# A change to a kernel

A Trainium2 kernel in Tile for eight cores. Each change is traced through the code before it is run; then its result is given, and at the end why.

## The inputs

From the reference program:

~~~python
kernel_name = 'mk_recurrent_d2_jaxref_r4_41cfc6'
~~~

The reference program's inputs, by name, type and shape, before any split over the cores:

~~~text
L0_attn_x: bfloat16 [4, 1024, 256]
L0_attn_qkv_w: bfloat16 [256, 768]
L0_attn_qkv_b: bfloat16 [768]
L0_attn_proj_w: bfloat16 [256, 256]
L0_attn_proj_b: bfloat16 [256]
L0_attn_rel_bias: bfloat16 [127, 16]
L0_ffn_w_router: bfloat16 [256, 32]
L0_ffn_w_gate: bfloat16 [32, 256, 256]
L0_ffn_w_up: bfloat16 [32, 256, 256]
L0_ffn_w_down: bfloat16 [32, 256, 256]
L1_attn_Wq: bfloat16 [256, 256]
L1_attn_bq: bfloat16 [256]
L1_attn_Wk: bfloat16 [256, 256]
L1_attn_bk: bfloat16 [256]
L1_attn_Wv: bfloat16 [256, 256]
L1_attn_bv: bfloat16 [256]
L1_ffn_Wg: bfloat16 [256, 8]
L1_ffn_bg: bfloat16 [8]
L1_ffn_W1: bfloat16 [8, 256, 1024]
L1_ffn_b1: bfloat16 [8, 1024]
L1_ffn_W2: bfloat16 [8, 1024, 256]
L1_ffn_b2: bfloat16 [8, 256]
~~~

## The kernel

This version passes the check below.

~~~python
import numpy as np
import ml_dtypes
import concourse.bass as bass
import concourse.tile as tile
from concourse import mybir
F32 = mybir.dt.float32
BF = mybir.dt.bfloat16
U32 = mybir.dt.uint32
AF = mybir.ActivationFunctionType
OP = mybir.AluOpType
AX = mybir.AxisListType
GROUPS = [list(range(8))]
NB = 129
def input_shard_spec():
    ax = ("core_a", "core_b", "hbm")
    return {
        "L0_attn_x": (("core_a", "core_b"), "hbm", None),
        "L0_ffn_w_gate": (ax, None, None),
        "L0_ffn_w_up": (ax, None, None),
        "L0_ffn_w_down": (ax, None, None),
    }
def _consts():
    bf = ml_dtypes.bfloat16
    p = np.arange(128)
    ident = np.eye(128)
    ustrict = (p[:, None] < p[None, :]).astype(np.float64)
    uincl = (p[:, None] <= p[None, :]).astype(np.float64)
    nlow = -(p[:, None] >= p[None, :]).astype(np.float64)
    ones = np.ones((128, 128))
    seg = np.tile((np.arange(128) % 32 != 0)[None, :], (128, 1))
    iorow = np.repeat(np.arange(128)[None, :], 128, 0)
    ca = np.concatenate([ident, ones, iorow], 1).astype(bf)
    cb = np.concatenate([ustrict, uincl, nlow, seg], 1).astype(bf)
    bins = np.array(list(range(1, 128)) + [0, 128])
    e = np.arange(256)
    ang = 2 * np.pi * np.outer(e, bins) / 256
    Fr, Fi = np.cos(ang), -np.sin(ang)
    Fi[:, 127:] = 0
    Fm = np.concatenate([Fr, Fi], 1)
    fwd = Fm.reshape(2, 128, 258).transpose(1, 0, 2)
    wgt = np.where((bins == 0) | (bins == 128), 1.0, 2.0) / 256
    Ir = (np.cos(ang) * wgt).T
    Ii = (-np.sin(ang) * wgt).T[:127]
    inv = np.concatenate([Ir, Ii], 0).reshape(2, 128, 256).transpose(1, 0, 2)
    cf = np.concatenate([fwd.reshape(128, -1), inv.reshape(128, -1)], 1).astype(bf)
    ex = np.arange(32)
    core, e4 = ex // 4, ex % 4
    iota32 = np.tile(1.0 * ex, (128, 1))
    B1 = np.tile(1024.0 * e4 + 128 * core, (128, 1))
    B2 = np.tile(4096.0 + 32 * e4 - 128 - 1024 * e4, (128, 1))
    coef = np.tile(128.0 - 32 * np.arange(4), (128, 1))
    col = np.tile(np.arange(32.0), (128, 1))
    pp = p[:, None].astype(np.float64)
    mh = np.tile(np.array([-0.5] * 4 + [0.5, -1.0, 0, 0]), (128, 1))
    hmask = np.zeros((128, 8))
    for h in range(8):
        hmask[16 * h : 16 * h + 16, h] = 1
    cs = np.concatenate([iota32, B1, B2, coef, col, pp, mh, hmask], 1).astype(np.float32)
    pc = np.zeros((8, 128, 24), np.float32)
    for r in range(8):
        pc[r, :, 0:4] = 4 * r + np.arange(4)
        pc[r, :, 4:12] = np.arange(8) < r
        pc[r, :, 12:20] = (np.arange(8) == r - 1) * (r % 2)
    hsel = np.zeros((16, 16, 64))
    for h in range(16):
        hsel[h, h] = 1
    hsel = hsel.reshape(16, 1024).astype(bf)
    return ca, cb, cf, cs, pc, hsel
class _InOrder:
    def __init__(self, tc, engine):
        self._tc, self._engine = tc, engine
    def __getattr__(self, name):
        fn = getattr(self._engine, name)
        return lambda *a, **k: self._tc.keep_in_program_order(fn(*a, **k))
def kernel(tc, ins, outs):
    nc = tc.nc
    V, S, G, PE = (_InOrder(tc, e) for e in (nc.vector, nc.scalar, nc.gpsimd, nc.tensor))
    SP = nc.sync
    out = outs[0]
    ca_np, cb_np, cf_np, cs_np, pc_np, hsel_np = _consts()
    ca_d = nc.inline_tensor(ca_np, name="ca")
    cb_d = nc.inline_tensor(cb_np, name="cb")
    cf_d = nc.inline_tensor(cf_np, name="cf")
    cs_d = nc.inline_tensor(cs_np, name="cs")
    pc_d = nc.inline_tensor(pc_np, name="pc")
    hsel_d = nc.inline_tensor(hsel_np, name="hsel")
    y_all = nc.dram_tensor("y_all", [5, 8, 128, 256], BF)
    x_all = nc.dram_tensor("x_all", [128, 8, 1024], BF)
    with (
        tc.sbuf_pool(name="sb", bufs=1) as sb,
        tc.sbuf_pool(name="wk", bufs=2) as wk,
        tc.psum_pool(name="pg", bufs=4) as pg,
        tc.psum_pool(name="pb", bufs=2) as pb,
    ):
        def T(name, shape, dt=F32, tag=None):
            return sb.tile(shape, dt, name=name, tag=tag or name)
        def P1(shape=(128, 512), dt=F32):
            return pg.tile(list(shape), dt, name="pg1", tag="pg1")
        def P2(shape=(128, 1024), dt=F32):
            return pb.tile(list(shape), dt, name="pb1", tag="pb1")
        def AG(dst, src, pattern, stream, sizes=None):
            with tc.collective(replica_groups=GROUPS, shared_outs=[dst], sems=1, stream=stream) as cc:
                (recv,) = cc.sems
                inc = cc.remote_dma_broadcast_einops(dst, src, remote_sem=recv, repeat=pattern)
                cc.wait_inc(recv, inc, acquire=[dst])
        x_sb = T("x_sb", [128, 4, 256], BF)
        wr = T("wr", [128, 2, 32], BF)
        ca = T("ca", [128, 384], BF)
        cb = T("cb", [128, 512], BF)
        cs = T("cs", [128, cs_np.shape[1]])
        pc = T("pc", [128, 24])
        xin = ins["L0_attn_x"][:, :, :].rearrange("b (c p) d -> p (b c) d", p=128)
        SP.dma_start(out=x_sb[:], in_=xin)
        nc.scalar.dma_start(out=ca[:], in_=ca_d[:, :])
        SP.dma_start(out=wr[:], in_=ins["L0_ffn_w_router"][:, :].rearrange("(k p) e -> p k e", p=128))
        nc.scalar.dma_start(out=cs[:], in_=cs_d[:, :])
        wqkv = T("wqkv", [128, 2, 768], BF)
        nc.scalar.dma_start(out=wqkv[:], in_=ins["L0_attn_qkv_w"][:, :].rearrange("(k p) e -> p k e", p=128))
        bq6 = T("bq6", [6, 128], BF)
        pid = SP.partition_id()
        SP.dma_start(out=pc[:], in_=pc_d[bass.ds(pid, 1), :, :].rearrange("o p k -> p (o k)"))
        SP.dma_start(out=cb[:], in_=cb_d[:, :])
        SP.dma_start(out=bq6[:], in_=ins["L0_attn_qkv_b"][:].rearrange("(m p) -> m p", p=128))
        relT = T("relT", [64, 64, 16], BF)
        rb = ins["L0_attn_rel_bias"][:, :]
        SP.dma_start(out=relT[:].rearrange("q j h -> q (j h)"), in_=bass.AP(rb.tensor, rb.offset, [[16, 64], [1, 1024]]))
        hsel = T("hsel", [16, 1024], BF)
        SP.dma_start(out=hsel[:], in_=hsel_d[:, :])
        def hold(inst, after, why):
            tc.add_manual_dep(
                inst.ins, after.ins.name, mybir.DependencyInfo(mybir.DependencyClass.Sync, mybir.DependencyReason.DATA), reason=why
            )
        wg = T("wg", [128, 4, 2, 256], BF)
        wu = T("wu", [128, 4, 2, 256], BF)
        wd = T("wd", [128, 4, 2, 256], BF)
        wp = T("wp", [128, 2, 256], BF)
        bp = T("bp", [1, 256], BF)
        cf = T("cf", [128, cf_np.shape[1]], BF)
        fwd = cf[:, 0:516].rearrange("p (k n) -> p k n", k=2)
        inv = cf[:, 516:1028].rearrange("p (k n) -> p k n", k=2)
        whr = T("whr", [128, 3, 2, 256], BF)
        bhr = T("bhr", [3, 256], BF)
        wg1 = T("wg1", [128, 2, 8], BF)
        bg1 = T("bg1", [1, 8], BF)
        b1r = T("b1r", [64, 128], BF)
        b2r = T("b2r", [8, 256], BF)
        W1 = T("W1", [128, 8, 2, 1024], BF)
        W2 = T("W2", [128, 8, 8, 256], BF)
        def load_l0(after):
            for t, n in ((wg, "gate"), (wu, "up"), (wd, "down")):
                i = SP.dma_start(out=t[:].rearrange("p e k f -> p (e k) f"), in_=ins["L0_ffn_w_" + n][:, :, :].rearrange("e (k p) f -> p (e k) f", p=128))
                hold(i, after, "behind the routing exchange")
            i = SP.dma_start(out=wp[:], in_=ins["L0_attn_proj_w"][:, :].rearrange("(k p) e -> p k e", p=128))
            hold(i, after, "behind the routing exchange")
            i = SP.dma_start(out=bp[:], in_=ins["L0_attn_proj_b"][:].unsqueeze(0))
            hold(i, after, "behind the routing exchange")
        def load_l1(after):
            chain = [after, after]
            def ld(o, i):
                d = SP.dma_start(out=o, in_=i)
                hold(d, chain[-2], "two loads in flight")
                chain.append(d)
            ld(cf[:], cf_d[:, :])
            for i, n in enumerate("qkv"):
                ld(whr[:, i], ins["L1_attn_W" + n][:, :].rearrange("(k p) d -> p k d", p=128))
                ld(bhr[i : i + 1, :], ins["L1_attn_b" + n][:].unsqueeze(0))
            ld(wg1[:], ins["L1_ffn_Wg"][:, :].rearrange("(k p) e -> p k e", p=128))
            ld(bg1[:], ins["L1_ffn_bg"][:].unsqueeze(0))
            ld(b1r[:], ins["L1_ffn_b1"][:, :].rearrange("e (t p) -> (e t) p", p=128))
            ld(b2r[:], ins["L1_ffn_b2"][:, :])
            for e in range(8):
                ld(W1[:, e], ins["L1_ffn_W1"][e].rearrange("(k p) f -> p k f", p=128))
                ld(W2[:, e], ins["L1_ffn_W2"][e].rearrange("(t p) d -> p t d", p=128))
        ident, ones, iorow = ca[:, 0:128], ca[:, 128:256], ca[:, 256:384]
        ustr, uinc, nlow, seg = (cb[:, 128 * i : 128 * i + 128] for i in range(4))
        iota32, B1, B2 = cs[:, 0:32], cs[:, 32:64], cs[:, 64:96]
        coef, colv, pv = cs[:, 96:100], cs[:, 100:132], cs[:, 132:133]
        mh, hmask = cs[:, 133:141], cs[:, 141:149]
        myexp, prior, carsel = pc[:, 0:4], pc[:, 4:12], pc[:, 12:20]
        mm, tp = PE.matmul, PE.transpose
        vB = T("vB", [128, 8, 8, 2, 17], BF)
        G.memset(vB[:], 0.0)
        for h2 in range(2):
            G.memset(vB[64 * h2 : 64 * h2 + 64, :, :, h2, 16], 1.0)
        exc = T("exc", [128, 5, 32], BF)
        G.memset(exc[:, 0, :], 0.0)
        bias = T("bias", [64, 16, 64], BF)
        G.tensor_copy(out=bias[:], in_=relT[:, ::-1, :].rearrange("q j h -> q h j"))
        i2 = T("i2", [64, 2, 64], BF)
        for w in range(2):
            G.tensor_copy(out=i2[:, w, :], in_=ident[0:64, 0:64])
        def transpose_all(src, nm, tag=None):
            dst = T(nm, [128, 2, 512], BF, tag=tag)
            for k in range(2):
                pt = P1((128, 1024), BF)
                for c in range(4):
                    tp(out=pt[:, c * 128 : c * 128 + 128], in_=src[:, c, k * 128 : k * 128 + 128], identity=ident)
                (S.copy if k else V.tensor_copy)(out=dst[:, k, :], in_=pt[:, 0:512])
            return dst
        one512 = T("one512", [1, 512], BF)
        V.memset(one512[:], 1.0)
        warm = T("warm", [1, 1])
        S.activation(out=warm[:], in_=one512[:, 0:1], func=AF.Sqrt)
        swp = P1()
        for k in range(2):
            mm(swp[:, 0:32], ones, wr[:, k, :], start=(k == 0), stop=(k == 1))
        ast = T("ast", [128, 4, 6])
        mv1 = T("mv1", [128, 4, 2])
        rs1 = T("rs1", [128, 4])
        for c in range(2):
            V.bn_stats(out=ast[:, c, :], in_=x_sb[:, c, :])
        wcn = T("wcn", [128, 2, 32])
        whl = T("whl", [128, 2, 2, 32], BF)
        for k in range(2):
            V.scalar_tensor_tensor(out=wcn[:, k], in0=swp[:, 0:32], scalar=-1.0 / 256, in1=wr[:, k], op0=OP.mult, op1=OP.add)
        V.tensor_copy(out=whl[:, :, 0, :], in_=wcn[:])
        V.tensor_tensor(out=whl[:, :, 1, :], in0=wcn[:], in1=whl[:, :, 0, :], op=OP.subtract)
        xT = T("xT", [128, 2, 512], BF)
        for k in range(2):
            pt = P1((128, 1024), BF)
            for c in range(4):
                tp(out=pt[:, c * 128 : c * 128 + 128], in_=x_sb[:, c, k * 128 : k * 128 + 128], identity=ident)
            (V.tensor_copy if k == 0 else S.copy)(out=xT[:, k, :], in_=pt[:, 0:512])
        for c in range(2, 4):
            V.bn_stats(out=ast[:, c, :], in_=x_sb[:, c, :])
        for c in range(4):
            V.bn_aggr(out=mv1[:, c, :], in_=ast[:, c, :])
        V.tensor_scalar(rs1[:], mv1[:, :, 1], 1e-5, None, OP.add)
        lgp = P1()
        lg = lgp[:, 0:128].rearrange("p (c e) -> p c e", c=4)
        for c in range(4):
            for k in range(2):
                for a in range(2):
                    mm(lg[:, c, :], xT[:, k, c * 128 : c * 128 + 128], whl[:, k, a, :], start=(k + a == 0), stop=(k + a == 2))
        mx8 = T("mx8", [128, 4, 8])
        ix8 = T("ix8", [128, 4, 8], U32)
        for c in range(4):
            V.max(out=mx8[:, c, :], in_=lg[:, c, :])
        for c in range(4):
            V.max_index(out=ix8[:, c, :], in_max=mx8[:, c, :], in_values=lg[:, c, :])
        pay = T("pay", [128, 4])
        V.tensor_copy(out=pay[:], in_=ix8[:, :, 0])
        ev = T("ev", [128, 8, 4])
        with tc.collective(replica_groups=GROUPS, shared_outs=[ev[:]], sems=1, stream="idx") as cc:
            (recv,) = cc.sems
            inc = cc.remote_dma_broadcast_einops(ev[:], pay[:], remote_sem=recv, repeat="R p f -> S p R f")
            S.activation(out=rs1[:], in_=rs1[:], func=AF.Sqrt)
            V.reciprocal(out=rs1[:], in_=rs1[:])
            xn = T("xn", [128, 4, 256], BF)
            for c in range(4):
                xn_last = V.tensor_scalar(xn[:, c, :], x_sb[:, c, :], mv1[:, c, 0:1], rs1[:, c : c + 1], OP.subtract, OP.mult)
            load_l0(xn_last)
            iox = T("iox", [128, 128, 32], BF)
            for q in range(4):
                S.copy(out=iox[:, :, 8 * q : 8 * q + 8], in_=iorow.unsqueeze(2).to_broadcast([128, 128, 8]))
            B432 = [128, 4, 32]
            oh = T("oh", B432, BF)
            tmp = T("tmp432", B432)
            V.tensor_tensor(
                out=oh[:], in0=iota32.unsqueeze(1).to_broadcast(B432), in1=pay[:].unsqueeze(2).to_broadcast(B432), op=OP.is_equal
            )
            for c in range(4):
                G.tensor_tensor(out=exc[:, c + 1, :], in0=exc[:, c, :], in1=oh[:, c, :], op=OP.add)
            cc.wait_inc(recv, inc, acquire=[ev[:]])
        with tc.collective(replica_groups=GROUPS, shared_outs=[x_all[:, :, :]], sems=1, stream="xall") as cc:
            (recv,) = cc.sems
            inc = cc.remote_dma_broadcast_einops(x_all[:, :, :], xn[:].rearrange("p c d -> p (c d)"), remote_sem=recv, repeat="R p f -> S p R f")
            bcol = T("bcol", [128, 6])
            pt = P1((128, 1024), BF)
            tp(out=pt[:, 0:6], in_=bq6[:], identity=ident[0:6, 0:6])
            V.tensor_scalar(bcol[:, 0:2], pt[:, 0:2], 0.25, None, OP.mult)
            V.tensor_copy(out=bcol[:, 2:6], in_=pt[:, 2:6])
            bvc = T("bvc", [128, 2], BF)
            V.tensor_copy(out=bvc[:], in_=pt[:, 4:6])
            xnT = transpose_all(xn, "xnT")
            qT = T("qT", [128, 2, 512], BF)
            kT = T("kT", [128, 2, 512], BF)
            kM = T("kM", [128, 2, 8, 8, 64], BF)
            def qk(m, o):
                pp_ = P1()
                cc_ = slice(o + m * 128, o + m * 128 + 128)
                for k in range(2):
                    mm(pp_[:], wqkv[:, k, cc_], xnT[:, k, :], start=(k == 0), stop=(k == 1))
                if o == 0:
                    S.activation(out=qT[:, m, :], in_=pp_[:], func=AF.Identity, scale=0.25, bias=bcol[:, m : m + 1])
                else:
                    S.activation(out=kT[:, m, :], in_=pp_[:], func=AF.Identity, bias=bcol[:, 2 + m : 3 + m])
            def kmask(engine, m, hs):
                ks = kT[:, m, :].rearrange("p (w k) -> p w k", w=8)
                for h in hs:
                    if engine is S:
                        S.activation(out=kM[:, m, :, h, :], in_=ks, func=AF.Copy, scale=hmask[:, h : h + 1])
                    else:
                        engine.tensor_scalar(kM[:, m, :, h, :], ks, hmask[:, h : h + 1], None, OP.mult)
            qk(0, 256)
            E3 = [128, 4, 32]
            evf = ev[:].rearrange("p r c -> p (r c)")
            MB = T("MB", [128, 2, 4, 32], BF)
            M = T("M", E3, BF)
            V.tensor_tensor(
                out=M[:], in0=evf.unsqueeze(1).to_broadcast(E3), in1=myexp.unsqueeze(2).to_broadcast(E3), op=OP.is_equal
            )
            Mf = M[:].rearrange("p e j -> p (e j)")
            sc = T("sc", [128, 128], BF)
            V.tensor_tensor_scan(out=sc[:], data0=seg, data1=Mf, initial=0.0, op0=OP.mult, op1=OP.add)
            posg = P1()
            mm(posg[:, 0:128], nlow, Mf, start=True, stop=False)
            mm(posg[:, 0:128], ones, sc[:], start=False, stop=True)
            pg3 = posg[:, 0:128].rearrange("p (e j) -> p e j", e=4)
            V.scalar_tensor_tensor(out=MB[:, 0], in0=pg3, scalar=160.0, in1=M[:], op0=OP.is_lt, op1=OP.mult)
            V.scalar_tensor_tensor(out=MB[:, 1], in0=pg3, scalar=128.0, in1=MB[:, 0], op0=OP.is_ge, op1=OP.mult)
            R2 = T("R2", E3)
            V.tensor_tensor(out=R2[:], in0=pg3, in1=MB[:, 0], op=OP.mult)
            R1 = T("R1", E3)
            V.tensor_tensor(out=R1[:], in0=MB[:, 1], in1=coef.unsqueeze(2).to_broadcast(E3), op=OP.mult)
            V.tensor_tensor(out=R2[:], in0=R2[:], in1=R1[:], op=OP.subtract)
            row = T("row", [128, 32], BF)
            with nc.allow_low_precision("rows below 128 are exact in bf16"):
                V.tensor_reduce(out=row[:], in_=R2[:].rearrange("p e j -> p j e"), axis=AX.X, op=OP.add)
            RH = T("RH", [128, 2, 2, 4, 32], BF)
            MB8 = MB[:].rearrange("p a e j -> p (a e) j")
            G.tensor_tensor(
                out=RH[:, 0].rearrange("p a e j -> p (a e) j"), in0=MB8, in1=colv.unsqueeze(1).to_broadcast([128, 8, 32]), op=OP.mult
            )
            G.tensor_scalar(RH[:, 1].rearrange("p a e j -> p (a e) j"), MB8, pv, None, OP.mult)
            OHs = T("OHs", [128, 128, 32], BF)
            for q in range(4):
                js = slice(8 * q, 8 * q + 8)
                V.tensor_tensor(
                    out=OHs[:, :, js], in0=iox[:, :, js], in1=row[:, js].unsqueeze(1).to_broadcast([128, 128, 8]), op=OP.is_equal
                )
            qk(0, 0)
            qk(1, 256)
            qk(1, 0)
            posp = P1()
            mm(posp[:, 0:160], ones, exc[:].rearrange("p c e -> p (c e)"), start=True, stop=False)
            mm(posp[:, 0:128], ustr, oh[:].rearrange("p c e -> p (c e)"), start=False, stop=True)
            pay2 = T("pay2", [128, 32])
            S.copy(out=pay2[:], in_=posp[:, 128:160])
            lposp = T("lposp", B432)
            S.copy(out=lposp[:], in_=posp[:, 0:128].rearrange("p (c e) -> p c e", c=4))
            kmask(V, 0, (0, 1, 2))
            kmask(S, 0, (3, 4, 5, 6))
            kmask(G, 0, (7,))
            idp = P1()
            for j in range(32):
                mm(
                    idp[:, 0:16],
                    OHs[:, :, j],
                    RH[:].rearrange("p h a e j -> p (h a e) j")[:, :, j],
                    start=(j == 0),
                    stop=(j == 31),
                )
            lo_ = T("lo_", [128, 8])
            V.tensor_scalar(lo_[:], idp[:, 8:16], 32.0, None, OP.mult)
            idl = T("idl", [128, 8])
            V.tensor_tensor(out=idl[:], in0=idp[:, 0:8], in1=lo_[:], op=OP.add)
            idx = T("idx", [128, 5], U32)
            ids = T("ids", [128, 1])
            V.tensor_reduce(out=ids[:], in_=idl[:, 4:8], axis=AX.X, op=OP.add)
            V.tensor_copy(out=idx[:, 4:5], in_=ids[:])
            V.tensor_tensor(out=idx[:, 0:4], in0=idl[:, 0:4], in1=idl[:, 4:8], op=OP.subtract)
            kmask(V, 1, (0, 1, 2, 3))
            kmask(G, 1, (4,))
            kmask(S, 1, (5, 6, 7))
            cc.wait_inc(recv, inc, acquire=[x_all[:, :, :]])
        xg = T("xg", [128, 5, 256], BF)
        xrows = x_all[:, :, :].rearrange("p r (c d) -> (p r c) d", c=4)
        for t in (4, 0, 1, 2, 3):
            gat = G.indirect_dma_start(
                out=xg[:, t, :], out_offset=None, in_=xrows, in_offset=bass.IndirectOffsetOnAxis(ap=idx[:, t : t + 1], axis=0)
            )
        load_l1(gat)
        ecnt = T("ecnt", [128, 8, 32])
        AG(ecnt[:], pay2[:], "R p f -> S p R f", "cnt")
        wv4 = wqkv[:, :, 512:768].rearrange("p k (a b d) -> p k b a d", a=8, b=2)
        def v_proj(wq):
            pp_ = P1()
            for w in range(4):
                ww = 4 * wq + w
                for h2 in range(2):
                    o_ = pp_[64 * h2 : 64 * h2 + 64, w * 128 : w * 128 + 128]
                    for k in range(2):
                        mm(o_, xnT[:, k, 64 * ww : 64 * ww + 64], wv4[:, k, h2], start=(k == 0), stop=(k == 1))
            for h2 in range(2):
                ps = slice(64 * h2, 64 * h2 + 64)
                S.copy(out=vB[ps, 4 * wq : 4 * wq + 4, :, h2, 0:16], in_=pp_[ps, :].rearrange("p (w a d) -> p w a d", w=4, a=8))
        bpp = T("bpp", [1, 256], BF)
        sO = T("sO", [128, 4, 256], BF)
        aoT = T("aoT", [128, 2, 512], BF)
        aob = T("aob", [128, 4, 256], BF)
        at = {}
        def a_scores(pr):
            sp = P2()
            at[pr] = {"sp": sp}
            for m in range(2):
                sl = sp[:, 512 * m : 512 * m + 512]
                for w2 in range(2):
                    w = 2 * pr + w2
                    mm(
                        sl[64 * w2 : 64 * w2 + 64, :],
                        qT[:, m, 64 * w : 64 * w + 64],
                        kM[:, m, w].rearrange("p h k -> p (h k)"),
                        start=True,
                        stop=False,
                    )
                mm(sl, i2[:].rearrange("p a b -> p (a b)"), bias[:, 8 * m : 8 * m + 8, :].rearrange("p h k -> p (h k)"), start=False, stop=True)
            smx = wk.tile([128, 16], BF, name="smx", tag="smx")
            with nc.allow_low_precision("softmax is invariant to the shift; bf16 max"):
                V.tensor_reduce(out=smx[:], in_=sp[:].rearrange("p (h k) -> p h k", h=16), axis=AX.X, op=OP.max, negate=True)
            at[pr]["smx"] = smx
        def a_exp(pr):
            sp, smx = at[pr]["sp"], at[pr]["smx"]
            ptm = P1((128, 1024), BF)
            tp(out=ptm[0:16, 0:128], in_=smx[:], identity=ident)
            mT = wk.tile([16, 128], BF, name="mT", tag="mT")
            V.tensor_copy(out=mT[:], in_=ptm[0:16, 0:128])
            for m in range(2):
                mm(sp[:, 512 * m : 512 * m + 512], mT[:], hsel[:, 512 * m : 512 * m + 512], start=False, stop=True, skip_group_check=True)
            pe_ = wk.tile([128, 1024], BF, name="pe_", tag="pe_")
            S.activation(out=pe_[:], in_=sp[:], func=AF.Exp)
            at[pr]["pe"] = pe_
        def a_tr(pr):
            pe_ = at[pr]["pe"]
            pt = P1((128, 1024), BF)
            for hp in range(8):
                tp(out=pt[:, hp * 128 : hp * 128 + 128], in_=pe_[:, hp * 128 : hp * 128 + 128], identity=ident)
            pT = wk.tile([128, 1024], BF, name="pT", tag="pT")
            V.tensor_copy(out=pT[:], in_=pt[:])
            at[pr]["pT"] = pT
        def a_av(pr):
            pT = at[pr]["pT"]
            op_ = P1()
            for w2 in range(2):
                w = 2 * pr + w2
                for hp in range(8):
                    mm(
                        op_[64 * w2 : 64 * w2 + 64, hp * 34 : hp * 34 + 34],
                        pT[:, hp * 128 + 64 * w2 : hp * 128 + 64 * w2 + 64],
                        vB[:, w, hp].rearrange("p a b -> p (a b)"),
                        start=True,
                        stop=True,
                    )
            o3 = op_[:, 0:272].rearrange("p (h d) -> p h d", h=16)
            rc = wk.tile([128, 16], F32, name="rc", tag="rc")
            V.reciprocal(out=rc[:], in_=o3[:, :, 16])
            V.tensor_tensor(
                out=aob[:, pr, :].rearrange("p (h d) -> p h d", h=16),
                in0=o3[:, :, 0:16],
                in1=rc[:].unsqueeze(2).to_broadcast([128, 16, 16]),
                op=OP.mult,
            )
        def a_proj(pr):
            pt2 = P1((128, 1024), BF)
            for k in range(2):
                tp(out=pt2[:, k * 128 : k * 128 + 128], in_=aob[:, pr, k * 128 : k * 128 + 128], identity=ident)
            S.copy(out=aoT[:, :, pr * 128 : pr * 128 + 128], in_=pt2[:, 0:256].rearrange("p (k n) -> p k n", k=2))
            pp_ = P1()
            for k in range(2):
                mm(pp_[:, 0:256], aoT[:, k, pr * 128 : pr * 128 + 128], wp[:, k, :], start=(k == 0), stop=False)
            mm(pp_[:, 0:256], one512[:, 0:128], bpp[:], start=False, stop=True)
            S.mul(out=sO[:, pr, :], in_=pp_[:, 0:256], mul=0.5)
        xgT = T("xgT", [128, 2, 4, 160], BF)
        y_sb = T("y_sb", [128, 5, 256], BF)
        hx = T("hx", [128, 4, 2, 160], BF)
        def x_tr(t):
            pt = P1((128, 1024), BF)
            for k in range(2):
                tp(out=pt[:, k * 128 : k * 128 + 128], in_=xg[:, t, k * 128 : k * 128 + 128], identity=ident)
            if t == 4:
                V.tensor_copy(out=xgT[:, :, :, 128:160], in_=pt[:, 0:256].rearrange("p (k e n) -> p k e n", k=2, e=4))
            else:
                V.tensor_copy(out=xgT[:, :, t, 0:128], in_=pt[:, 0:256].rearrange("p (k n) -> p k n", k=2))
        def f_up(e):
            gu2 = P2()
            gp, up = gu2[:, 0:512], gu2[:, 512:1024]
            for w, pp_ in ((wg, gp), (wu, up)):
                for f in range(2):
                    for k in range(2):
                        mm(pp_[:, f * 160 : f * 160 + 160], w[:, e, k, f * 128 : f * 128 + 128], xgT[:, k, e, :], start=(k == 0), stop=(k == 1))
            th = wk.tile([128, 320], F32, name="th", tag="th")
            S.activation(out=th[:], in_=gp[:, 0:320], func=AF.Tanh, scale=0.5)
            gu = wk.tile([128, 320], F32, name="gu", tag="gu")
            V.scalar_tensor_tensor(out=gu[:], in0=th[:], scalar=1.0, in1=gp[:, 0:320], op0=OP.add, op1=OP.mult)
            V.scalar_tensor_tensor(
                out=hx[:, e].rearrange("p f n -> p (f n)"), in0=gu[:], scalar=0.5, in1=up[:, 0:320], op0=OP.mult, op1=OP.mult
            )
        def f_down(e):
            yp = P1()
            for f in range(2):
                mm(yp[:, 0:256], hx[:, e, f, 0:128], wd[:, e, f, :], start=(f == 0), stop=(f == 1))
            S.copy(out=y_sb[:, e, :], in_=yp[:, 0:256])
        lpos = T("lpos", [128, 4])
        V.tensor_tensor(out=tmp[:], in0=oh[:], in1=lposp[:], op=OP.mult)
        V.tensor_reduce(out=lpos[:], in_=tmp[:], axis=AX.X, op=OP.add)
        b1s = T("b1s", [128, 4])
        b2s = T("b2s", [128, 4])
        for dst, Bx in ((b1s, B1), (b2s, B2)):
            V.tensor_tensor(out=tmp[:], in0=oh[:], in1=Bx.unsqueeze(1).to_broadcast(B432), op=OP.mult)
            V.tensor_reduce(out=dst[:], in_=tmp[:], axis=AX.X, op=OP.add)
        lm = T("lm", B432)
        V.tensor_tensor(out=lm[:], in0=lg, in1=mx8[:, :, 0:1].to_broadcast(B432), op=OP.subtract)
        zs = T("zs", [128, 4])
        for c in range(4):
            S.activation(out=lm[:, c, :], in_=lm[:, c, :], func=AF.Exp, scale=rs1[:, c : c + 1], accum_out=zs[:, c : c + 1])
        gate = T("gate", [128, 4])
        a_scores(0)
        a_scores(1)
        x_tr(4)
        a_exp(0)
        x_tr(0)
        f_up(0)
        v_proj(0)
        x_tr(1)
        f_up(1)
        f_down(0)
        v_proj(1)
        x_tr(2)
        f_up(2)
        f_down(1)
        a_exp(1)
        a_tr(0)
        x_tr(3)
        f_up(3)
        f_down(2)
        a_av(0)
        f_down(3)
        yo = P1()
        for e in range(4):
            for f in range(2):
                mm(yo[32 * e : 32 * e + 32, 0:256], hx[:, e, f, 128:160], wd[:, e, f, :], start=(f == 0), stop=(f == 1))
        S.copy(out=y_sb[:, 4, :], in_=yo[:, 0:256])
        ydst = [y_all[t, :, :, :] for t in range(5)]
        with tc.collective(replica_groups=GROUPS, shared_outs=ydst, sems=1, stream="y") as cc:
            (recv,) = cc.sems
            inc = 0
            for t in range(5):
                inc += cc.remote_dma_broadcast_einops(ydst[t], y_sb[:, t, :], remote_sem=recv, repeat="R p f -> S R p f")
            V.reciprocal(out=gate[:], in_=zs[:])
            pbm = T("pbm", [128, 32, 8])
            V.tensor_tensor(
                out=pbm[:], in0=ecnt[:].rearrange("p r e -> p e r"), in1=prior.unsqueeze(1).to_broadcast([128, 32, 8]), op=OP.mult
            )
            pbase = T("pbase", [128, 32])
            V.tensor_reduce(out=pbase[:], in_=pbm[:], axis=AX.X, op=OP.add)
            V.tensor_tensor(out=tmp[:], in0=oh[:], in1=pbase[:].unsqueeze(1).to_broadcast(B432), op=OP.mult)
            gpos = T("gpos", [128, 4])
            V.tensor_reduce(out=gpos[:], in_=tmp[:], axis=AX.X, op=OP.add)
            V.tensor_tensor(out=gpos[:], in0=gpos[:], in1=lpos[:], op=OP.add)
            ge = T("ge", [128, 4])
            V.scalar_tensor_tensor(out=ge[:], in0=gpos[:], scalar=160.0, in1=gate[:], op0=OP.is_lt, op1=OP.mult)
            V.tensor_scalar(gpos[:], gpos[:], 159.0, None, OP.min)
            hr = T("hr", [128, 4])
            V.scalar_tensor_tensor(out=hr[:], in0=gpos[:], scalar=128.0, in1=b2s[:], op0=OP.is_ge, op1=OP.mult)
            V.tensor_tensor(out=b1s[:], in0=gpos[:], in1=b1s[:], op=OP.add)
            hidx = T("hidx", [128, 4], U32)
            V.tensor_tensor(out=hidx[:], in0=hr[:], in1=b1s[:], op=OP.add)
            pp_ = P1()
            for k in range(2):
                mm(pp_[0:1, 0:256], bvc[:, k : k + 1], wp[:, k, :], start=(k == 0), stop=(k == 1))
            V.tensor_tensor(out=bpp[:], in0=pp_[0:1, 0:256], in1=bp[:], op=OP.add)
            a_scores(2)
            a_tr(1)
            a_scores(3)
            a_av(1)
            a_exp(2)
            a_proj(0)
            a_exp(3)
            a_tr(2)
            a_proj(1)
            a_av(2)
            a_tr(3)
            a_av(3)
            a_proj(2)
            a_proj(3)
            cc.wait_inc(recv, inc, acquire=ydst)
        yt = T("yt", [128, 4, 256], BF, tag="relT")
        yrows = y_all[:, :, :, :].rearrange("t r p d -> (t r p) d")
        for c in range(4):
            G.indirect_dma_start(
                out=yt[:, c, :], out_offset=None, in_=yrows, in_offset=bass.IndirectOffsetOnAxis(ap=hidx[:, c : c + 1], axis=0)
            )
        WF = T("WF", [128, 3, 2, 258], BF)
        bF = T("bF", [1, 3, 258], BF)
        bhT = T("bhT", [128, 2, 3], BF)
        def wfreq(i):
            for m in range(2):
                pp_ = P1()
                for k in range(2):
                    mm(pp_[:, 0:258], whr[:, i, k, m * 128 : m * 128 + 128], fwd[:, k, :], start=(k == 0), stop=(k == 1))
                S.copy(out=WF[:, i, m, :], in_=pp_[:, 0:258])
            pp_ = P1()
            for k in range(2):
                mm(pp_[0:1, 0:258], bhT[:, k, i : i + 1], fwd[:, k, :], start=(k == 0), stop=(k == 1))
            S.copy(out=bF[:, i, :], in_=pp_[0:1, 0:258])
        x2 = T("x2", [128, 4, 256], tag="wg")
        xn2 = T("xn2", [128, 4, 256], BF, tag="qT")
        x2T = T("x2T", [128, 2, 512], BF, tag="kT")
        bst = T("bst", [128, 4, 6])
        mv2 = T("mv2", [128, 4, 2])
        rs2 = T("rs2", [128, 4])
        nb2 = T("nb2", [128, 4])
        def x2_a(c):
            r = wk.tile([128, 256], F32, name="r", tag="r")
            V.scalar_tensor_tensor(out=r[:], in0=yt[:, c, :], scalar=ge[:, c : c + 1], in1=xn[:, c, :], op0=OP.mult, op1=OP.add)
            th2 = wk.tile([128, 256], F32, name="th2", tag="th2")
            S.activation(out=th2[:], in_=r[:], func=AF.Tanh, scale=0.5)
            rr[c] = (r, th2)
        def x2_b(c):
            r, th2 = rr[c]
            V.scalar_tensor_tensor(out=r[:], in0=th2[:], scalar=1.0, in1=r[:], op0=OP.add, op1=OP.mult)
            V.tensor_tensor(out=r[:], in0=r[:], in1=sO[:, c, :], op=OP.mult)
            V.tensor_tensor(out=x2[:, c, :], in0=r[:], in1=x_sb[:, c, :], op=OP.add)
            V.bn_stats(out=bst[:, c, :], in_=x2[:, c, :])
            V.bn_aggr(out=mv2[:, c, :], in_=bst[:, c, :])
            cc_ = slice(c, c + 1)
            G.tensor_scalar(rs2[:, cc_], mv2[:, cc_, 1], 1e-5, None, OP.add)
            G.tensor_tensor(out=rs2[:, cc_], in0=rs2[:, cc_], in1=mh[:, 0:1], op=OP.pow)
            G.tensor_scalar(nb2[:, cc_], mv2[:, cc_, 0], rs2[:, cc_], -1.0, OP.mult, OP.mult)
        def x2_c(c):
            cc_ = slice(c, c + 1)
            S.activation(out=xn2[:, c, :], in_=x2[:, c, :], func=AF.Identity, scale=rs2[:, cc_], bias=nb2[:, cc_])
            pt = P1((128, 1024), BF)
            for k in range(2):
                tp(out=pt[:, k * 128 : k * 128 + 128], in_=xn2[:, c, k * 128 : k * 128 + 128], identity=ident)
            V.tensor_copy(out=x2T[:, :, c * 128 : c * 128 + 128], in_=pt[:, 0:256].rearrange("p (k n) -> p k n", k=2))
        rr = {}
        pt = P1((128, 1024), BF)
        for k in range(2):
            tp(out=pt[:, 4 * k : 4 * k + 3], in_=bhr[:, k * 128 : k * 128 + 128], identity=ident[0:3, 0:3])
        S.copy(out=bhT[:], in_=pt[:, 0:8].rearrange("p (k n) -> p k n", k=2)[:, :, 0:3])
        b1T = T("b1T", [128, 64])
        pt = P1((128, 1024), BF)
        tp(out=pt[:, 0:64], in_=b1r[:], identity=ident[0:64, 0:64])
        S.copy(out=b1T[:], in_=pt[:, 0:64])
        for i in range(3):
            wfreq(i)
        x2_a(0)
        x2_a(1)
        x2_b(0)
        x2_a(2)
        x2_b(1)
        x2_c(0)
        x2_a(3)
        x2_b(2)
        x2_c(1)
        x2_b(3)
        x2_c(2)
        x2_c(3)
        glp = P1()
        gl = glp[:, 0:32].rearrange("p (c e) -> p c e", c=4)
        for c in range(4):
            for k in range(2):
                mm(gl[:, c, :], x2T[:, k, c * 128 : c * 128 + 128], wg1[:, k, :], start=(k == 0), stop=False)
            mm(gl[:, c, :], one512[:, 0:128], bg1[:], start=False, stop=True)
        B48 = [128, 4, 8]
        l1 = T("l1", B48)
        V.tensor_copy(out=l1[:], in_=gl)
        m8 = T("m8", B48)
        i8 = T("i8", B48, U32)
        for c in range(4):
            V.max(out=m8[:, c, :], in_=l1[:, c, :])
        for c in range(4):
            V.max_index(out=i8[:, c, :], in_max=m8[:, c, :], in_values=l1[:, c, :])
        pe1 = T("pe1", B48)
        V.tensor_tensor(out=pe1[:], in0=m8[:], in1=m8[:, :, 0:1].to_broadcast(B48), op=OP.subtract)
        S.activation(out=pe1[:], in_=pe1[:], func=AF.Exp)
        z1 = T("z1", [128, 4])
        V.tensor_reduce(out=z1[:], in_=pe1[:], axis=AX.X, op=OP.add)
        if2 = T("if2", [128, 4, 2])
        V.tensor_copy(out=if2[:], in_=i8[:, :, 0:2])
        den = T("den", [128, 4])
        V.tensor_scalar(den[:], pe1[:, :, 1], 1.0, None, OP.add)
        V.scalar_tensor_tensor(out=den[:], in0=z1[:], scalar=1e-8, in1=den[:], op0=OP.mult, op1=OP.add)
        V.reciprocal(out=den[:], in_=den[:])
        w12 = T("w12", [128, 4, 2])
        V.tensor_tensor(out=w12[:], in0=pe1[:, :, 0:2], in1=den[:].unsqueeze(2).to_broadcast([128, 4, 2]), op=OP.mult)
        cw = T("cw", B48)
        ok = [T("ok0", B48), T("ok1", B48)]
        for k in range(2):
            V.tensor_tensor(
                out=ok[k][:],
                in0=iota32[:, 0:8].unsqueeze(1).to_broadcast(B48),
                in1=if2[:, :, k : k + 1].to_broadcast(B48),
                op=OP.is_equal,
            )
            V.tensor_tensor(out=ok[k][:], in0=ok[k][:], in1=w12[:, :, k : k + 1].to_broadcast(B48), op=OP.mult)
        V.tensor_tensor(out=cw[:], in0=ok[0][:], in1=ok[1][:], op=OP.add)
        cwb = T("cwb", B48, BF)
        V.tensor_copy(out=cwb[:], in_=cw[:])
        cwT = T("cwT", [8, 512], BF)
        acc = T("acc", [128, 4, 256], tag="wu")
        def second_bias():
            pt = P1((128, 1024), BF)
            for c in range(4):
                tp(out=pt[0:8, c * 128 : c * 128 + 128], in_=cwb[:, c, :], identity=ident)
            V.tensor_copy(out=cwT[:], in_=pt[0:8, 0:512])
            for c in range(4):
                pp_ = P1()
                mm(pp_[:, 0:256], cwT[:, c * 128 : c * 128 + 128], b2r[:], start=True, stop=True)
                V.tensor_copy(out=acc[:, c, :], in_=pp_[:, 0:256])
        f = T("f", [128, 4, 3, 2, NB], BF, tag="vB")
        hr_ = T("hr_", [128, 4, 5, NB], tag="kM")
        mag, raw = hr_[:, :, 0:3, :], hr_[:, :, 3:5, :]
        xk = T("xk", [128, 4, 2, NB], BF, tag="aob")
        s1 = T("s1", [128, 4, 256], BF, tag="wd")
        def cmul(dst, a, b, conj):
            ta = wk.tile([128, 2, NB], F32, name="ta", tag="th")
            tb = wk.tile([128, 2, NB], F32, name="tb", tag="gu")
            V.tensor_tensor(out=ta[:], in0=a, in1=b, op=OP.mult)
            V.tensor_tensor(out=tb[:, 0, :], in0=a[:, 0, :], in1=b[:, 1, :], op=OP.mult)
            V.tensor_tensor(out=tb[:, 1, :], in0=a[:, 1, :], in1=b[:, 0, :], op=OP.mult)
            V.tensor_tensor(out=dst[:, 0, :], in0=ta[:, 0, :], in1=ta[:, 1, :], op=OP.add if conj else OP.subtract)
            V.tensor_tensor(out=dst[:, 1, :], in0=tb[:, 1, :], in1=tb[:, 0, :], op=OP.subtract if conj else OP.add)
        xk2 = lambda c: xk[:, c].rearrange("p a n -> p (a n)")
        def freq(c, i):
            pp_ = P1()
            for k in range(2):
                mm(pp_[:, 0:258], x2T[:, k, c * 128 : c * 128 + 128], WF[:, i, k, :], start=(k == 0), stop=False)
            mm(pp_[:, 0:258], one512[:, 0:128], bF[:, i, :], start=False, stop=True)
            S.copy(out=f[:, c, i].rearrange("p a n -> p (a n)"), in_=pp_[:, 0:258])
            if i == 2:
                sq = wk.tile([128, 3, 2, NB], F32, name="sq", tag="pe_")
                V.tensor_tensor(out=sq[:], in0=f[:, c], in1=f[:, c], op=OP.mult)
                V.tensor_tensor(out=mag[:, c], in0=sq[:, :, 0, :], in1=sq[:, :, 1, :], op=OP.add)
                cmul(raw[:, c], f[:, c, 1], f[:, c, 2], False)
        def units():
            mflat = mag[:].rearrange("p c b n -> p c (b n)")
            S.activation(out=mflat, in_=mflat, func=AF.Sqrt)
            V.tensor_scalar(mflat, mflat, 1e-8, None, OP.add)
            V.tensor_tensor(out=mag[:, :, 1, :], in0=mag[:, :, 1, :], in1=mag[:, :, 2, :], op=OP.mult)
            V.reciprocal(out=mag[:, :, 1, :], in_=mag[:, :, 1, :])
            for c in range(4):
                V.tensor_tensor(out=xk[:, c], in0=raw[:, c], in1=mag[:, c, 1, :].unsqueeze(1).to_broadcast([128, 2, NB]), op=OP.mult)
        def units_q():
            V.reciprocal(out=mag[:, :, 0, :], in_=mag[:, :, 0, :])
        tall = T("tall", [128, 8, 2])
        cd = T("cd", [128, 2, 2, 128], BF)
        def carry():
            totp = P1()
            for b in range(2):
                for c in range(4):
                    mm(totp[:, b : b + 1], xk2(c)[:, 128 * b : 128 * b + 128], ones[:, 0:1], start=(c == 0), stop=(c == 3))
            tot = T("tot", [128, 2])
            V.tensor_copy(out=tot[:], in_=totp[:, 0:2])
            AG(tall[:], tot[:], "R p f -> S p R f", "car")
            cm = T("cm", [128, 8, 2])
            G.tensor_tensor(out=cm[:], in0=tall[:], in1=carsel.unsqueeze(2).to_broadcast([128, 8, 2]), op=OP.mult)
            car = T("car", [128, 2])
            V.tensor_reduce(out=car[:], in_=cm[:].rearrange("p r b -> p b r"), axis=AX.X, op=OP.add)
            carh = T("carh", [128, 2], BF)
            carl = T("carl", [128, 2])
            V.tensor_copy(out=carh[:], in_=car[:])
            carf = T("carf", [128, 2])
            V.tensor_copy(out=carf[:], in_=carh[:])
            V.tensor_tensor(out=carl[:], in0=car[:], in1=carf[:], op=OP.subtract)
            for b in range(2):
                G.tensor_scalar(cd[:, b, 0, :], ident, carf[:, b : b + 1], None, OP.mult)
                G.tensor_scalar(cd[:, b, 1, :], ident, carl[:, b : b + 1], None, OP.mult)
        ob = {}
        def unbind_a(c):
            cp = P1()
            mm(cp[:, 0:258], uinc, xk2(c), start=True, stop=False)
            for c2 in range(c):
                mm(cp[:, 0:258], ones, xk2(c2), start=False, stop=False)
            for b in range(2):
                for a in range(2):
                    mm(cp[:, 128 * b : 128 * b + 128], ones, cd[:, b, a, :], start=False, stop=(a == 1 and b == 1))
            o_ = wk.tile([128, 2, NB], BF, name="o_", tag="o_")
            oc = wk.tile([128, 2, NB], F32, name="oc", tag="r")
            cmul(oc[:], cp[:, 0:258].rearrange("p (a n) -> p a n", a=2), f[:, c, 0], True)
            V.tensor_tensor(out=o_[:], in0=oc[:], in1=mag[:, c, 0, :].unsqueeze(1).to_broadcast([128, 2, NB]), op=OP.mult)
            ob[c] = o_
        def unbind_b(c):
            of = ob[c][:].rearrange("p a n -> p (a n)")
            pt2 = P1((128, 1024), BF)
            for k in range(2):
                tp(out=pt2[:, k * 128 : k * 128 + 128], in_=of[:, k * 128 : k * 128 + 128], identity=ident)
            oT = wk.tile([128, 2, 128], BF, name="oT", tag="oT")
            V.tensor_copy(out=oT[:], in_=pt2[:, 0:256].rearrange("p (k n) -> p k n", k=2))
            ob[c] = oT
        def unbind_c(c):
            oT = ob[c]
            pp_ = P1()
            for k in range(2):
                mm(pp_[:, 0:256], oT[:, k, :], inv[:, k, :], start=(k == 0), stop=(k == 1))
            V.tensor_scalar(s1[:, c, :], pp_[:, 0:256], 0.5, None, OP.mult)
        fill = {}
        for n in range(12):
            fill[(n // 4, 2 * (n % 4) + 1)] = [lambda n=n: freq(n // 3, n % 3)]
        fill[(1, 2)] = [second_bias]
        fill[(3, 0)] = [units]
        fill[(4, 7)] = [carry, units_q]
        for c in range(4):
            fill.setdefault((5 + c // 3, (3 * c) % 9), []).append(lambda c=c: unbind_a(c))
            fill.setdefault((5 + (3 * c + 5) // 8, (3 * c + 5) % 8), []).append(lambda c=c: unbind_b(c))
            fill.setdefault((5 + (3 * c + 7) // 8, (3 * c + 7) % 8), []).append(lambda c=c: unbind_c(c))
        hTs = {}
        yps = {}
        def up(e, ft):
            if ft == 0:
                hTs[e] = T("hT", [128, 8, 512], BF, tag=("iox", "OHs")[e % 2])
            pp_ = P1()
            for k in range(2):
                mm(pp_[:], W1[:, e, k, ft * 128 : ft * 128 + 128], x2T[:, k, :], start=(k == 0), stop=(k == 1))
            S.activation(out=hTs[e][:, ft, :], in_=pp_[:], func=AF.Gelu_apprx_tanh, bias=b1T[:, e * 8 + ft : e * 8 + ft + 1])
        def comb(e, c, yp):
            V.scalar_tensor_tensor(out=acc[:, c, :], in0=yp, scalar=cw[:, c, e : e + 1], in1=acc[:, c, :], op0=OP.mult, op1=OP.add)
        def down(e, g):
            c, half = g // 2, g % 2
            if e == 7:
                if half == 0:
                    yps[e] = P1()
                yp = yps[e][:, 0:256]
            else:
                if g % 4 == 0:
                    yps[e] = pb.tile([128, 512], F32, name="yp", tag="pb1")
                yp = yps[e][:, (c % 2) * 256 : (c % 2) * 256 + 256]
            for ft in range(4 * half, 4 * half + 4):
                mm(yp, hTs[e][:, ft, c * 128 : c * 128 + 128], W2[:, e, ft, :], start=(ft == 0), stop=(ft == 7))
            if half and (e == 7):
                comb(e, c, yp)
                finish(c)
            elif half and c % 2:
                comb(e, c - 1, yps[e][:, 0:256])
                comb(e, c, yp)
        fin = T("fin", [128, 4, 256], BF, tag="xT")
        def finish(c):
            th3 = wk.tile([128, 256], F32, name="th2", tag="th2")
            S.activation(out=th3[:], in_=acc[:, c, :], func=AF.Tanh, scale=0.5)
            r = wk.tile([128, 256], F32, name="r3", tag="r")
            V.scalar_tensor_tensor(out=r[:], in0=th3[:], scalar=1.0, in1=acc[:, c, :], op0=OP.add, op1=OP.mult)
            V.tensor_tensor(out=r[:], in0=r[:], in1=s1[:, c, :], op=OP.mult)
            V.tensor_tensor(out=fin[:, c, :], in0=r[:], in1=x2[:, c, :], op=OP.add)
        for e in range(-1, 8):
            for g in range(8):
                if e == 2:
                    if g == 0:
                        for g2 in range(8):
                            up(e + 1, g2)
                elif e < 7:
                    up(e + 1, g)
                if e >= 0:
                    down(e, g)
                for fn in fill.pop((e + 1, g), []):
                    fn()
        assert not fill, fill
        oall = T("oall", [128, 4, 8, 256], BF, tag="kM")
        o4 = out[:, :, :].rearrange("b s d -> (b s) d").rearrange("(r c p) d -> c p r d", r=8, p=128)
        odst = [oall[:, c] for c in range(4)]
        with tc.collective(replica_groups=GROUPS, shared_outs=odst, sems=4, stream="out") as cc:
            incs = []
            for c in range(4):
                incs.append(cc.remote_dma_broadcast_einops(odst[c], fin[:, c, :], remote_sem=cc.sems[c], repeat="R p f -> S p R f"))
            for c in range(4):
                cc.wait_inc(cc.sems[c], incs[c], acquire=[odst[c]])
        for c in range(4):
            SP.dma_start(out=o4[c], in_=oall[:, c])
~~~

## The check

Each version is built for the chip and then run in the instruction-level simulator with its race detector on. The run must end, and the outputs must be finite and agree with the reference within bounds. A version can fail by a data race, a semaphore race, a deadlock, NaN or inf, wrong values, a read of memory that it has not written, or a refusal by the build. The simulator fills memory that was never written with NaN and refuses most reads of bytes that still belong to an earlier tile. Tile gives a tile its slot at its first write; tiles of one tag take their slots in the order in which the code first writes them, while other ready work may be reordered; a deadlock over slots is found when the kernel is built. The race detector takes semaphore waits and drains, with what follows from them, as order. Queue order serves between TensorE's matmuls and transposes, except in the row-tile case below; on another engine it does not order a compute instruction's write after an earlier compute instruction's read, whatever the distance. It also counts as data races, when nothing orders them, two engines on one PSUM bank and 32-partition quadrant, reads included; two matmuls from different row tiles of one tiling mode into one bank and quadrant; and two Pool instructions in which different Q7 cores both read or both write the same 16 partitions, the cores being counted from each operand's start partition. A wait on an engine's compute instruction covers its earlier compute instructions. Most reads of SBUF or PSUM bytes last written under another tensor's name are refused, padding included.

## Change 1, to the kernel above

~~~diff
--- before.py
+++ after.py
@@ -146,20 +146,22 @@
         b2r = T("b2r", [8, 256], BF)
         W1 = T("W1", [128, 8, 2, 1024], BF)
         W2 = T("W2", [128, 8, 8, 256], BF)
-        def load_l0(after):
-            for t, n in ((wg, "gate"), (wu, "up"), (wd, "down")):
-                i = SP.dma_start(out=t[:].rearrange("p e k f -> p (e k) f"), in_=ins["L0_ffn_w_" + n][:, :, :].rearrange("e (k p) f -> p (e k) f", p=128))
+        def load_l0(after, which):
+            for t, n in which:
+                if n in ("gate", "up", "down"):
+                    i = SP.dma_start(out=t[:].rearrange("p e k f -> p (e k) f"), in_=ins["L0_ffn_w_" + n][:, :, :].rearrange("e (k p) f -> p (e k) f", p=128))
+                elif n == "w":
+                    i = SP.dma_start(out=t[:], in_=ins["L0_attn_proj_w"][:, :].rearrange("(k p) e -> p k e", p=128))
+                else:
+                    i = SP.dma_start(out=t[:], in_=ins["L0_attn_proj_b"][:].unsqueeze(0))
                 hold(i, after, "behind the routing exchange")
-            i = SP.dma_start(out=wp[:], in_=ins["L0_attn_proj_w"][:, :].rearrange("(k p) e -> p k e", p=128))
-            hold(i, after, "behind the routing exchange")
-            i = SP.dma_start(out=bp[:], in_=ins["L0_attn_proj_b"][:].unsqueeze(0))
-            hold(i, after, "behind the routing exchange")
+        def load_one(chain, o, i):
+            d = SP.dma_start(out=o, in_=i)
+            hold(d, chain[-2], "two loads in flight")
+            chain.append(d)
         def load_l1(after):
             chain = [after, after]
-            def ld(o, i):
-                d = SP.dma_start(out=o, in_=i)
-                hold(d, chain[-2], "two loads in flight")
-                chain.append(d)
+            ld = lambda o, i: load_one(chain, o, i)
             ld(cf[:], cf_d[:, :])
             for i, n in enumerate("qkv"):
                 ld(whr[:, i], ins["L1_attn_W" + n][:, :].rearrange("(k p) d -> p k d", p=128))
@@ -168,6 +170,9 @@
             ld(bg1[:], ins["L1_ffn_bg"][:].unsqueeze(0))
             ld(b1r[:], ins["L1_ffn_b1"][:, :].rearrange("e (t p) -> (e t) p", p=128))
             ld(b2r[:], ins["L1_ffn_b2"][:, :])
+        def load_w(after):
+            chain = [after, after]
+            ld = lambda o, i: load_one(chain, o, i)
             for e in range(8):
                 ld(W1[:, e], ins["L1_ffn_W1"][e].rearrange("(k p) f -> p k f", p=128))
                 ld(W2[:, e], ins["L1_ffn_W2"][e].rearrange("(t p) d -> p t d", p=128))
@@ -249,10 +254,11 @@
             xn = T("xn", [128, 4, 256], BF)
             for c in range(4):
                 xn_last = V.tensor_scalar(xn[:, c, :], x_sb[:, c, :], mv1[:, c, 0:1], rs1[:, c : c + 1], OP.subtract, OP.mult)
-            load_l0(xn_last)
+            load_l0(xn_last, ((wg, "gate"), (wu, "up")))
             iox = T("iox", [128, 128, 32], BF)
             for q in range(4):
                 S.copy(out=iox[:, :, 8 * q : 8 * q + 8], in_=iorow.unsqueeze(2).to_broadcast([128, 128, 8]))
+            S.activation(out=warm[:], in_=one512[:, 0:1], func=AF.Exp)
             B432 = [128, 4, 32]
             oh = T("oh", B432, BF)
             tmp = T("tmp432", B432)
@@ -366,12 +372,15 @@
             cc.wait_inc(recv, inc, acquire=[x_all[:, :, :]])
         xg = T("xg", [128, 5, 256], BF)
         xrows = x_all[:, :, :].rearrange("p r (c d) -> (p r c) d", c=4)
+        gats = []
         for t in (4, 0, 1, 2, 3):
             gat = G.indirect_dma_start(
                 out=xg[:, t, :], out_offset=None, in_=xrows, in_offset=bass.IndirectOffsetOnAxis(ap=idx[:, t : t + 1], axis=0)
             )
-        load_l1(gat)
+            gats.append(gat)
+        load_l0(gats[0], ((wd, "down"), (wp, "w"), (bp, "b")))
         ecnt = T("ecnt", [128, 8, 32])
+        load_l1(gats[4])
         AG(ecnt[:], pay2[:], "R p f -> S p R f", "cnt")
         wv4 = wqkv[:, :, 512:768].rearrange("p k (a b d) -> p k b a d", a=8, b=2)
         def v_proj(wq):
@@ -472,8 +481,7 @@
             else:
                 V.tensor_copy(out=xgT[:, :, t, 0:128], in_=pt[:, 0:256].rearrange("p (k n) -> p k n", k=2))
         def f_up(e):
-            gu2 = P2()
-            gp, up = gu2[:, 0:512], gu2[:, 512:1024]
+            gp, up = P1(), P1()
             for w, pp_ in ((wg, gp), (wu, up)):
                 for f in range(2):
                     for k in range(2):
@@ -498,44 +506,50 @@
         for dst, Bx in ((b1s, B1), (b2s, B2)):
             V.tensor_tensor(out=tmp[:], in0=oh[:], in1=Bx.unsqueeze(1).to_broadcast(B432), op=OP.mult)
             V.tensor_reduce(out=dst[:], in_=tmp[:], axis=AX.X, op=OP.add)
-        lm = T("lm", B432)
-        V.tensor_tensor(out=lm[:], in0=lg, in1=mx8[:, :, 0:1].to_broadcast(B432), op=OP.subtract)
-        zs = T("zs", [128, 4])
-        for c in range(4):
-            S.activation(out=lm[:, c, :], in_=lm[:, c, :], func=AF.Exp, scale=rs1[:, c : c + 1], accum_out=zs[:, c : c + 1])
-        gate = T("gate", [128, 4])
         a_scores(0)
+        v_proj(0)
         a_scores(1)
         x_tr(4)
-        a_exp(0)
         x_tr(0)
         f_up(0)
-        v_proj(0)
+        v_proj(1)
+        a_exp(0)
         x_tr(1)
         f_up(1)
         f_down(0)
-        v_proj(1)
+        a_tr(0)
+        a_exp(1)
         x_tr(2)
         f_up(2)
         f_down(1)
-        a_exp(1)
-        a_tr(0)
+        a_scores(2)
         x_tr(3)
         f_up(3)
         f_down(2)
         a_av(0)
+        a_tr(1)
         f_down(3)
         yo = P1()
         for e in range(4):
             for f in range(2):
                 mm(yo[32 * e : 32 * e + 32, 0:256], hx[:, e, f, 128:160], wd[:, e, f, :], start=(f == 0), stop=(f == 1))
-        S.copy(out=y_sb[:, 4, :], in_=yo[:, 0:256])
+        ylast = S.copy(out=y_sb[:, 4, :], in_=yo[:, 0:256])
+        load_w(ylast)
         ydst = [y_all[t, :, :, :] for t in range(5)]
         with tc.collective(replica_groups=GROUPS, shared_outs=ydst, sems=1, stream="y") as cc:
             (recv,) = cc.sems
             inc = 0
             for t in range(5):
                 inc += cc.remote_dma_broadcast_einops(ydst[t], y_sb[:, t, :], remote_sem=recv, repeat="R p f -> S R p f")
+            a_scores(3)
+            a_exp(2)
+            a_av(1)
+            lm = T("lm", B432)
+            V.tensor_tensor(out=lm[:], in0=lg, in1=mx8[:, :, 0:1].to_broadcast(B432), op=OP.subtract)
+            zs = T("zs", [128, 4])
+            for c in range(4):
+                S.activation(out=lm[:, c, :], in_=lm[:, c, :], func=AF.Exp, scale=rs1[:, c : c + 1], accum_out=zs[:, c : c + 1])
+            gate = T("gate", [128, 4])
             V.reciprocal(out=gate[:], in_=zs[:])
             pbm = T("pbm", [128, 32, 8])
             V.tensor_tensor(
@@ -559,19 +573,14 @@
             for k in range(2):
                 mm(pp_[0:1, 0:256], bvc[:, k : k + 1], wp[:, k, :], start=(k == 0), stop=(k == 1))
             V.tensor_tensor(out=bpp[:], in0=pp_[0:1, 0:256], in1=bp[:], op=OP.add)
-            a_scores(2)
-            a_tr(1)
-            a_scores(3)
-            a_av(1)
-            a_exp(2)
             a_proj(0)
+            a_tr(2)
             a_exp(3)
-            a_tr(2)
             a_proj(1)
             a_av(2)
             a_tr(3)
+            a_proj(2)
             a_av(3)
-            a_proj(2)
             a_proj(3)
             cc.wait_inc(recv, inc, acquire=ydst)
         yt = T("yt", [128, 4, 256], BF, tag="relT")
~~~

### Trace

1. The hunks in order.
 - `load_l0(after, which)`: same five destinations, loaded in chosen groups. `load_one` is the former `ld`. `load_w(after)` takes the W1/W2 loads with its own chain.
 - First call loads only wg and wu, held on `xn_last`. A second write of `warm` (Exp) is added on ScalarE.
 - `gats` list; wd, wp and bp held on `gats[0]`; `load_l1(gats[4])`.
 - `f_up` takes two `P1()` tiles (tag pg1, four slots) in place of one `P2()` (tag pb1, two slots).
 - lm/zs/gate move into the y collective; the attention and FFN calls are reordered; `load_w(ylast)` is added.
 - The tail of the y collective is reordered.

2. Load helpers. Does every name still get its bytes before its first read? For n in gate/up/down the einops are the old ones; "w" gives wp `[128,2,256]` and the else arm gives bp `[1,256]` from `unsqueeze(0)`. wg and wu are written before `f_up(0)`. wd is first read in `f_down(0)`, wp in the `bvc` matmul, bp in the `bpp` add: all after `load_l0(gats[0], ...)` in the code, so Tile records those reads after the DMA writes. W1 and W2 are first read by `up(0, 0)` and `down(0, 0)` in the final loop, after `load_w`. All five old loads occur exactly once.

3. Chains by hand. In `load_w`, chain=[y,y]; d0 holds on y, d1 on chain[-2]=y, d2 on d0, and the sixteenth load, d15, on d13. Every hold points to an earlier instruction. The last `load_l1` loads may be in flight with d0 and d1, but their destinations are disjoint. `gats` receives t=4,0,1,2,3, so `gats[4]` exists and is the last gather, the same anchor as before. `ylast` comes from the same wrapper as `xn_last`, which the old code passed to `hold`. Can an SP wait close a cycle? ylast depends on wd, held on `gats[0]`, and wd precedes the W loads; no edge leads forward.

4. `S.activation(out=warm[:], in_=one512[:, 0:1], func=AF.Exp)`. one512 was set by memset; warm is [1,1], written by Sqrt earlier and read by nobody. The write-after-write is on one tile, tracked by Tile, on an engine kept in program order. exp(1) is finite. Sqrt on rs1 comes before it. It can only add a table load; the Trainium skill's ScalarE page says that the compiler places a load before each activation that needs one, so a later Tanh or Identity is not harmed.

5. `f_up` operands. gp and up are whole tiles of 512 fp32, one bank each; the slices reach column 320. Within gp, f=0 finishes both k before f=1's start clears the bank's bits, so no partial sum is lost. The first DVE op reads th (SBUF) and gp (PSUM); the second reads gu and up: one PSUM tensor each, within the Trainium skill's limit of one PSUM tensor input per VectorE instruction (PSUM page). ScalarE's tanh on gp can run during PE writes to up, since these are separate banks; Tile orders reads after the writes of gp.

6. pg1 occupancy, with lgp now living until the moved `V.tensor_tensor(out=lm[:], in0=lg, ...)`. Does that pin a slot into a deadlock? Program order is one valid serial order, and the wrapped engines keep it, so the count of live tiles along the code decides. lgp takes 1. `x_tr` and `v_proj` add 1 at a time. `f_up` adds 2: total 3. The next tile, such as `v_proj(1)`'s, is written after the last DVE reads of gp and up in code. `a_exp` adds ptm, `a_av` adds op_, yo adds 1. The peak is 3 if each is released at its last reader, 4 with one overlapping. Would a strict ring stall on lgp? The passing code already writes pt, two transpose tiles, four qk tiles, posg, posp and idp, ten in all, between lgp's write and its read at lm; four rotating slots could not do that, so free slots are taken. No cycle. The lgp bank is not reused meanwhile, so lg is intact at lm.

7. pb1 occupancy, two slots. scores(0), scores(1): 2 live. exp(0): 1. exp(1): 0. scores(2): 1. scores(3): 2. exp(2): 1. exp(3): 0. The `f_up` calls no longer ask for one. The yp tiles come later. Never 3.

8. wk tags, two slots each. smx follows the pb1 count: at most 2. mT opens and closes inside `a_exp`. pe_: exp0, tr0, exp1, tr1, exp2, tr2, exp3, tr3, so 1 live. pT: tr0, av0, tr1, av1, tr2, av2, tr3, av3, so 1 live. th and gu are local to `f_up`.

9. Data order in attention. av(0) and av(1) use windows 0-3, from `v_proj(0)`; av(2) and av(3) use 4-7, from `v_proj(1)`; both come before av(0). `a_proj(0)` follows the `bpp` add and av(0); `a_proj(1)` follows av(1); `a_proj(2)` follows av(2) and reads only aob slice 2, which av(3) does not write; `a_proj(3)` is last. `a_tr(2)` follows exp(2). Does the late shift matmul, `start=False` onto sp, still accumulate? sp owns its two banks, and no other start touches them between scores and exp; the DVE max read precedes it through Tile.

10. Moved lm block. rs1, mx8 and lg were final long before; zs is written by `accum_out` before `V.reciprocal(out=gate[:], in_=zs[:])`; gate is read later by ge. tmp is not used by the moved lines. These run between y's send and `cc.wait_inc`, where compute stood already, and touch neither y_sb nor y_all. The added `a_scores(3)`, `a_exp(2)` and `a_av(1)` are also clear of them.

11. Tag reuse further on: x2 over wg, acc over wu, s1 over wd, xn2 over qT, hr_ over kM, xk over aob, f over vB. Each later tile is first written after the old tile's last reader in code: qT and kM end at scores(3), vB at av(3), wd at yo. wd's first write is later in time but still ahead of s1's.

12. Weighing: no fault was found. The riskiest new access is the late read of lg in a pg1 slot held across the whole FFN; the line that closes it is `gp, up = P1(), P1()`, which raises the live count only to three of four, while pb1 stays at two. The remaining doubt is in how the builder schedules the collective and SP loads, which the printed lines do not show. The forecast is a pass.

Verdict before the run: it passes the check (chance of passing: 87 in 100).

### Result

The version passed the check.

## Why change 1 passed

A near version deadlocked:

~~~text
concourse.bass_interp.DeadlockException: Deadlock detected!
Tile pb1_479 (needed by I-480, InstMatmult from kernel.py::74) is waiting for a slot of tag 'pb1' (without tag= or offset=, a tile's tag is its name) of pool 'pb' (bufs=2); all of that tag's slots are held by pb1_434, pb1_462.
If the tiles on a line above must be live at the same time, raise bufs= for their tag or give some of them another tag.
Core 0, ins I-481, InstMatmult from kernel.py::74 deadlocked waiting for instruction I-480, InstMatmult from kernel.py::74 to start in instruction I-481
[cut]
~~~

From that version to this one:

~~~diff
--- before.py
+++ after.py
@@ -482,6 +482,5 @@
                 V.tensor_copy(out=xgT[:, :, t, 0:128], in_=pt[:, 0:256].rearrange("p (k n) -> p k n", k=2))
         def f_up(e):
-            gu2 = P2()
-            gp, up = gu2[:, 0:512], gu2[:, 512:1024]
+            gp, up = P1(), P1()
             for w, pp_ in ((wg, gp), (wu, up)):
                 for f in range(2):
~~~

The easiest place to break is PSUM slot tag pb1, which has two slots (`tc.psum_pool(name="pb", bufs=2)`). The new order runs `a_scores(0)`, `v_proj(0)`, `a_scores(1)`, `x_tr(4)`, `x_tr(0)`, `f_up(0)`, and only later `a_exp(0)`. Both score tiles are live until their Exp reads them, so both slots are taken when `f_up(0)` comes.

In the near version `f_up` began with `gu2 = P2()`, a third pb1 tile. The message reports pb1_479, needed by matmul I-480, waiting while pb1_434 and pb1_462 hold all slots. Those are likely the `sp` tiles of `a_scores(0)` and `a_scores(1)`, and pb1_479 likely `gu2` of `f_up(0)`; the message does not name them. Release of `sp` 0 needs the shift matmuls and Exp in `a_exp(0)`, which the code places after `f_up(0)`; `_InOrder` keeps TensorE in that order, so the wait never ends.

`gp, up = P1(), P1()` moves the two halves to tag pg1, with four slots. There lgp, still read by the moved lm line, plus gp and up make three. The pb1 count then stays at two. The starting kernel could use `P2()` because `a_exp(0)` stood before `f_up(0)`. The rule comes from the code and the message: a tag cannot have more live tiles than `bufs`.

On a chip. No chip run of this version is shown, and a pass in the simulator leaves that open.

The trace in hindsight. The forecast was right. Step 7 decided it: two pb1 tiles after `a_scores(1)`, and `f_up` no longer asks for one. Step 6 closed the other side, with lgp, gp and up making three of pg1's four slots; its ten tiles (one, two, four, three) recount correctly. The trace did not spell out that a `P2()` in `f_up(0)` would have been the third tile ahead of `a_exp(0)`. The pass settles its doubt about scheduling of the collective and the held SP loads for this build.

To carry over. When calls are reordered in a kernel that keeps engine program order, recount the live tiles of each PSUM tag at every new first write, taking a tile as live until its last reader in the code. A tile moved to another tag must be counted there too, with any tile whose last read was moved later.
